# A change to a kernel

A Trainium2 kernel in raw Bass. Each change is traced through the code before it is run; then its result is given, and at the end why.

## The inputs

The reference program's inputs, by name, type and shape:

~~~text
x: float32 [8, 100, 512]
ctx_2048: float32 [8, 361, 512]
g_xattn: float32 [1]
g_ffn: float32 [1]
L0_xattn_Wq: float32 [512, 512]
L0_xattn_bq: float32 [512]
L0_xattn_Wkv: float32 [512, 1024]
L0_xattn_bkv: float32 [1024]
L0_xattn_Wp: float32 [512, 512]
L0_xattn_bp: float32 [512]
L0_ffn_Wg: float32 [16, 512]
L0_ffn_W1: float32 [16, 352, 512]
L0_ffn_W3: float32 [16, 352, 512]
L0_ffn_W2: float32 [16, 512, 352]
L0_ffn_Ws1: float32 [704, 512]
L0_ffn_Ws3: float32 [704, 512]
L0_ffn_Ws2: float32 [512, 704]
~~~

## The kernel

This version passes the check below. Parts that the changes do not touch are left out, as marked.

~~~python
import math
from contextlib import ExitStack
import concourse.bass as bass
from concourse import mybir
def gated_xattn_moe_kernel(
    nc: bass.Bass,
    x: bass.AP,
    ctx_t: bass.AP,
    g_xattn: bass.AP,
    g_ffn: bass.AP,
    wq: bass.AP,
    bq: bass.AP,
    wkv: bass.AP,
    bkv: bass.AP,
    wp: bass.AP,
    bp: bass.AP,
    wg_t: bass.AP,
    w_up: bass.AP,
    w_down: bass.AP,
    out: bass.AP,
):
    f32, bf16, i16 = mybir.dt.float32, mybir.dt.bfloat16, mybir.dt.int16
    u8, u16 = mybir.dt.uint8, mybir.dt.uint16
    ALU, ACT, AX = mybir.AluOpType, mybir.ActivationFunctionType, mybir.AxisListType
    P = 128
    NTOK, D = x.shape
    DC = D // P
    NKEY = ctx_t.shape[2]
    H, HD = 16, 32
    HG = P // HD
    NG = H // HG
    T = (NTOK + P - 1) // P
    TAIL = NTOK - (T - 1) * P
    KT = (NKEY + P - 1) // P
    KPAD = KT * P
    PAIRS = NKEY // 2
    PC = (PAIRS + P - 1) // P
    PPAD = PC * P
    VPAD = 2 * PPAD
    E = wg_t.shape[2]
    EX = w_up.shape[0]
    INTER = w_up.shape[2] // (2 * DC)
    IC = w_down.shape[2] // D
    IW = [min(P, INTER - P * c) for c in range(IC)]
    EG, TOPG, TOPK = 4, 2, 4
    SHARED = EX - E
    MAXT = (NTOK * TOPK - E) // P + E + 1
    MINT = NTOK * TOPK // P
    SU = SHARED * T
    PRE = 9
    POST = SU - PRE
    def shared_step(u):
        if u < PRE - T:
            return 0, u
        return (1, u - (PRE - T)) if u < PRE else (0, u - T)
    ADDED = [0, 4, 10, 16, 4 * T]
    POS_STEP = 3
    POS, TOT = 0, T * E
    LN_EPS = 1e-5
    QSCALE = 1.0 / math.sqrt(HD)
    LOG255 = math.log(255.0)
    BANK = 512
    NB = 3
    BLOCK_W = [PAIRS // NB + (1 if i < PAIRS % NB else 0) for i in range(NB)]
    BLOCK_A = [sum(BLOCK_W[:i]) for i in range(NB)]
    MAX_SPANS, MAX_BANK = [[(0, 0), (1, 0)], [(0, 1)], [(0, 2), (1, 1)], [(1, 2)]], [0, 2]
    EXP_SPANS, EXP_BANK = [[(0, i), (1, i)] for i in range(NB)], [3, 5]
    NM, NE, OUT_BANK = len(MAX_SPANS), len(EXP_SPANS), 7
    ctx = ExitStack()
    with ctx:
        def sb(name, shape, dt):
            return ctx.enter_context(nc.sbuf_tensor(name, shape, dt))
        def sem(name):
            return ctx.enter_context(nc.semaphore(name))
        key_parts = nc.dram_tensor("key_parts", [KPAD, H * P], bf16, kind="Internal").ap()
        expert_in = nc.dram_tensor("expert_in", [(MAXT + 1) * P, D], f32, kind="Internal").ap()
        expert_out = nc.dram_tensor("expert_out", [(MAXT + 1) * P, D], f32, kind="Internal").ap()
        ZEROED = [(expert_in, a) for a in range(MAXT + 1)]
        ZEROED += [(expert_out, a) for a in range(MINT, MAXT + 1)]
        arena_a = sb("arena_a", [P, DC * KPAD + 3 * DC * D], f32)
        arena_b = sb("arena_b", [P, 4608], f32)
        x_sb = sb("x_sb", [P, T, D], f32)
        bias_rows = sb("bias_rows", [P, 3, D], f32)
        bv_col = sb("bv_col", [P, NG], f32)
        xt = sb("xt", [P, T * D], f32)
        q_t = sb("q_t", [P, H, T * P], bf16)
        v_q = sb("v_q", [P, 2 * PC, D], bf16)
# ... lines 88 to 92 left out
        ident = sb("ident", [P, P], f32)
# ... lines 94 to 145 left out
        before = sb("before", [P, E, E], f32)
        before_g = sb("before_g", [P, EG, EG], f32)
        ps = ctx.enter_context(nc.psum_tensor("ps", [P, 8, BANK], f32))
# ... lines 149 to 151 left out
        def bf_view(a, cols):
            return arena_a[:, a:a + cols // 2].bitcast(bf16)
# ... lines 154 to 157 left out
        NK = len(k_t)
# ... lines 159 to 161 left out
        def p_room(words):
            at[0] += words
            return arena_a[:, at[0] - words:at[0]]
        p_u8 = [p_room(PPAD // 2).bitcast(u8) for _ in range(NP8)]
        pt_u8 = [p_room(PPAD // 2).bitcast(u8) for _ in range(NT8)]
        p_t = [p_room(PPAD).bitcast(bf16).rearrange("p (c q) -> p c q", q=P) for _ in range(NPT)]
        UPC, DNC = 2 * DC * INTER, IC * D
        SLOT = UPC + DNC
        RING = 3
        def slot_for(n):
            return 0 if n == 0 else 1 + (n - 1) % RING
        x_rows = xt[:, 0:2 * D].rearrange("p (b d) -> p b d", b=2)
        xe_t = xt[:, 2 * D:4 * D].rearrange("p (b k q) -> p b k q", b=2, k=DC)
        y_rows = xt[:, 4 * D:6 * D].rearrange("p (b d) -> p b d", b=2)
        xn = arena_b[:, 0:T * D].rearrange("p (t d) -> p t d", t=T)
        v_f = arena_b[:, 0:KPAD]
        v_i = arena_b[:, KPAD:KPAD + PPAD].bitcast(i16).rearrange("p (j i) -> p j i", j=2)
        v_b = arena_b[:, KPAD:KPAD + PPAD].bitcast(bf16)
        v_fs = [v_f, xt[:, 0:KPAD]]
        x_t = xt[:, :].rearrange("p (k q) -> p k q", k=DC)
        attn = xt[:, :].rearrange("p (t d) -> p t d", t=T)
        zero_tile = xt[:, KPAD:KPAD + D]
        q_f32 = q_t[:, :, :].rearrange("p h q -> p (h q)").bitcast(f32)
        attn_t = q_f32[:, 0:DC * T * P].rearrange("p (k q) -> p k q", k=DC)
        x2_t = q_f32[:, DC * T * P:2 * DC * T * P].rearrange("p (k q) -> p k q", k=DC)
        y_sb = v_q[:, :, :].rearrange("p c d -> p (c d)").bitcast(f32)[:, 0:T * D].rearrange("p (t d) -> p t d", t=T)
        wp_sb = w_qkv[:, 0, :, :]
        h_act = proj_f
        h_mul = proj_d
        h_t = proj_r
# ... lines 192 to 199 left out
        NGATHER = 8
# ... lines 201 to 203 left out
        CTX_PIECE = 6 * P
# ... lines 205 to 209 left out
        s_xn = sem("normed_ready")
# ... lines 211 to 258 left out
        s_rows = sem("token_rows_ready")
        s_slots = sem("slots_ready")
        s_zero = sem("zeros_ready")
        s_ztile = sem("zero_tile_ready")
        s_xz = sem("expert_in_zeroed")
        s_scat = [sem(f"tokens_scattered_{j}") for j in range(TOPK)]
        s_win = [sem(f"weights_in_{i}") for i in range(RING + 1)]
        s_wready = sem("expert_weights_ready")
        s_xr = [sem("expert_rows_in_0"), sem("expert_rows_in_1")]
        s_xtr = sem("expert_rows_transposes_done")
        s_xec = sem("expert_rows_transposed_copied")
        s_h = sem("up_products_done")
        s_silu = sem("silu_done")
        s_hm = sem("hidden_ready")
        s_htr = sem("hidden_transposes_done")
        s_ht = sem("hidden_transposed_copied")
        s_y = sem("down_product_done")
        s_ya = sem("down_product_read")
        s_ys = [sem("expert_rows_out_0"), sem("expert_rows_out_1")]
# ... lines 278 to 285 left out
        s_sp = sem("sp_waits_passed")
        def rows_in(s, q):
            return 16 * (s // 2 + 1) if isinstance(s, int) else (s - q) * 8 + 16
        NV = (NKEY + BANK - 1) // BANK
        LEAD = 3
        NP = T + KT
        def spread(a, shape):
            return a.unsqueeze(2).to_broadcast(shape)
        GT = HG * (T - 1) + 1
        NTILE = NG * GT
        LAST = (NG - 1) * GT
        HEADWISE = (HG - 2) * (T - 1)
        LAST_PLACES = [(NG - 1, (NG - 1) * HG + i // (T - 1), i % (T - 1)) for i in range(HEADWISE)]
# ... lines 299 to 302 left out
        def tile_place(n):
            if n >= LAST:
                return LAST_PLACES[n - LAST]
            g, r = divmod(n, GT)
            return (g, None, T - 1) if r == GT - 1 else (g, g * HG + r // (T - 1), r % (T - 1))
        COMPLETE = [LAST + LAST_PLACES.index((NG - 1, H - 1, t)) for t in range(T - 1)]
        LAST_TAIL = LAST + LAST_PLACES.index((NG - 1, None, T - 1))
        INV_LAG = 3
        INV_ORDER = sorted([(n, t) for t, n in enumerate(COMPLETE)] + [(LAST_TAIL, None)], key=lambda a: a[0])
        block = ctx.enter_context(nc.Block())
        @block.sync
        def _(sp):
            for t in range(T):
                rows = P if t < T - 1 else TAIL
                if t == T - 1:
                    sp.wait_ge(s_pad, 1)
                sp.dma_start(x_sb[0:rows, t, :], x[t * P:t * P + rows, :]).then_inc(s_x[t], 16)
                if t == 1:
                    sp.dma_start(w_qkv[:, 0, :, :], wq.rearrange("(k p) n -> p k n", p=P)).then_inc(s_wq, 16)
# ... lines 322 to 343 left out
            KQ = 4
            KROWS = KPAD // KQ
            def load_key_rows(head, r):
                sp.dma_start_transpose(k_t[head % NK][:, r * KROWS:(r + 1) * KROWS].unsqueeze(1),
                                       key_parts[r * KROWS:(r + 1) * KROWS, head * P:(head + 1) * P]
                                       ).then_inc(s_kt[head % NK], 16)
            def load_keys(head):
                for r in range(KQ):
                    load_key_rows(head, r)
            def transpose_values(g):
                sp.wait_ge(s_vb, g + 1)
                sp.dma_start_transpose(v_q[:, :, g * P:(g + 1) * P], v_b).then_inc(s_vq, 16)
            GROUP_AT = {NV * (g + 1) + LEAD: g for g in range(NG)}
            for kt in range(KT):
                sp.wait_ge(s_parts, kt + 1)
                if kt < 2:
                    sp.wait_ge(s_fourth, kt + 1)
                sp.dma_start(key_parts[kt * P:(kt + 1) * P, :],
                             parts[:, (T + kt) % 2].rearrange("p h g d -> p (h g d)")).then_inc(s_kp[(T + kt) % 2], 16)
                if kt == 0:
                    sp.wait_ge(s_ztile, 1)
                for rows, a in ZEROED[len(ZEROED) * kt // KT:len(ZEROED) * (kt + 1) // KT]:
                    sp.dma_start(rows[a * P:(a + 1) * P, :], zero_tile).then_inc(s_xz, 16)
                if kt in GROUP_AT and kt < KT - 1:
                    transpose_values(GROUP_AT[kt])
            sp.wait_ge(s_kp[T % 2], 16 * ((KT + 1) // 2))
            sp.wait_ge(s_kp[(T + 1) % 2], 16 * (KT // 2))
            sp.wait_ge(s_proj, NP)
            load_keys(0)
            for g in range(NG - 1):
                if NV * (g + 1) + LEAD >= KT - 1:
                    transpose_values(g)
# ... lines 376 to 378 left out
            def transpose_p(n):
                sp.wait_ge(s_exp, NE * (n + 1))
                if n >= NT8:
                    sp.wait_ge(s_conv, n - NT8 + 1)
                sp.dma_start_transpose(pt_u8[n % NT8].bitcast(u16).rearrange("p (c q) -> p c q", q=P),
                                       p_u8[n % NP8].bitcast(u16)).then_inc(s_pt[n % NT8], 16)
            for n in range(NTILE):
                g, head, t = tile_place(n)
# ... lines 387 to 400 left out
            def load_weights(n):
                slot = slot_for(n)
                sp.dma_start(arena_a[:, slot * SLOT:slot * SLOT + UPC], w_up[n]).then_inc(s_win[slot], 16)
                sp.dma_start(arena_a[:, slot * SLOT + UPC:(slot + 1) * SLOT], w_down[n]).then_inc(s_win[slot], 16)
            def weights_ready(n):
                sp.wait_ge(s_win[slot_for(n)], 32 * (1 if n == 0 else (n - 1) // RING + 1))
                sp.sem_inc(s_wready, 1)
# ... lines 408 to 415 left out
            for n in range(4, EX):
# ... lines 417 to 420 left out
                else:
                    if leaves == SHARED:
                        sp.wait_ge(s_slots, 1)
                    e = leaves - SHARED
                    sp.wait_ge(s_y, sp.value_load(end_step[0:1, e:e + 1], min_val=1, max_val=PRE + MAXT))
                    sp.sem_inc(s_sp, 1)
                load_weights(n)
            weights_ready(EX - 2)
            weights_ready(EX - 1)
            for t in range(T):
                rows = P if t < T - 1 else TAIL
                sp.wait_ge(s_store, t + 1)
                sp.dma_start(out[t * P:t * P + rows, :], y_sb[0:rows, t, :]).then_inc(s_done, 16)
            sp.wait_ge(s_done, 16 * T)
        @block.tensor
        def _(pe):
            mm = nc.tensor.matmul
            def transpose_tile(src, t, done, copied, base, bank=0):
                if t >= 2:
                    pe.wait_ge(copied, base + t - 1)
                for k in range(DC):
                    last = nc.tensor.transpose(ps[:, bank + t % 2, k * P:(k + 1) * P],
                                               src[:, t, k * P:(k + 1) * P], ident[:, :])
                last.then_inc(done, 1)
            def project(j):
                if j == 0:
# ... lines 447 to 455 left out
                for k in range(DC):
                    src = x_t[:, k, j * P:(j + 1) * P] if j < T else ctx_sb[:, k, (j - T) * P:(j - T + 1) * P]
                    last = mm(ps[:, 2 + j % 2, :], src, w_qkv[:, 0 if j < T else 1, k, :],
                              start=(k == 0), stop=(k == DC - 1))
                last.then_inc(s_proj, 1)
            pe.wait_ge(s_ident, 1)
            for t in range(T):
                pe.wait_ge(s_xn, t + 1)
                transpose_tile(xn, t, s_tr, s_xt, 0)
                if t in (1, 2):
# ... lines 466 to 501 left out
            def for_max(n, j):
                if not 0 <= n < NTILE:
                    return
                g, head, t = tile_place(n)
                if t == 0 and j == 0:
                    pe.wait_ge(s_kt[head % NK], 16 * 4 * (head // NK + 1))
                c = NM * n + j
                if c >= 2:
                    pe.wait_ge(s_max, c - 1)
                products(n, MAX_SPANS[j], MAX_BANK[c % 2]).then_inc(s_qa, 1)
            def for_exp(n, j):
                if not 0 <= n < NTILE:
                    return
                c = NE * n + j
                if c >= 2:
                    pe.wait_ge(s_exp, c - 1)
                products(n, EXP_SPANS[j], EXP_BANK[c % 2]).then_inc(s_qb, 1)
            def weigh_values(n):
                if not 0 <= n < NTILE:
                    return
                g, head, t = tile_place(n)
                a, w = (g * P, P) if head is None else (head * HD, HD)
                pe.wait_ge(s_conv, n + 1)
                if n:
                    pe.wait_ge(s_ao, n)
                for c in range(2 * PC):
                    last = mm(ps[:, OUT_BANK, 0:w], p_t[n % NPT][:, c, :], v_q[:, c, a:a + w],
                              start=(c == 0), stop=(c == 2 * PC - 1))
                last.then_inc(s_av, 1)
            pe.wait_ge(s_qt[0], 16 * ((T + 1) // 2))
            pe.wait_ge(s_qt[1], 16 * (T // 2))
# ... lines 533 to 552 left out
            def turn_attention(t):
                if t < T - 1:
                    pe.wait_ge(s_attn, t + 1)
                else:
                    pe.wait_ge(s_tout, 16 * HG)
                transpose_tile(attn, t, s_otr, s_ot, 0)
            def project_out(t):
                pe.wait_ge(s_ot, t + 1)
                if t >= 2:
                    pe.wait_ge(s_x1, t - 1)
                for k in range(DC):
                    last = mm(ps[:, 2 + t % 2, :], attn_t[:, k, t * P:(t + 1) * P], wp_sb[:, k, :],
                              start=(k == 0), stop=(k == DC - 1))
                last.then_inc(s_out, 1)
            def turn_normed(t):
                pe.wait_ge(s_xn, T + t + 1)
                transpose_tile(xn, t, s_tr, s_xt, T, 5)
            def route(r):
                pe.wait_ge(s_xt, T + r + 1)
                for k in range(DC):
                    last = mm(ps[:, 4, r * E:(r + 1) * E], x2_t[:, k, r * P:(r + 1) * P], wg_sb[:, k, :],
                              start=(k == 0), stop=(k == DC - 1))
                return last
# ... lines 576 to 606 left out
            def positions():
                pe.wait_ge(s_sel, 1)
                flat = lambda a: a.rearrange("p t e -> p (t e)")
                mm(ps[:, 0, POS:POS + T * E], upper[:, :], flat(sel[:, :, :]), start=True, stop=False)
                mm(ps[:, 0, POS:POS + T * E], ones[:, :], flat(sel_before[:, :, :]), start=False, stop=True)
                mm(ps[:, 0, TOT:TOT + E], ones[:, :], sel_total[:, :], start=True, stop=True).then_inc(s_pos, 1)
            def up(src, col, q, w):
                for k in range(DC):
                    last = mm(ps[:, 1 + 2 * q + w, 0:INTER], src(k),
                              arena_a[:, bass.ds(col + (w * DC + k) * INTER, INTER)],
                              start=(k == 0), stop=(k == DC - 1))
                return last
            def transpose_hidden(u, q):
                pe.wait_ge(s_hm, u + 1)
                if not isinstance(u, int) or u >= 1:
                    pe.wait_ge(s_ht, u)
                for c in range(IC):
                    last = nc.tensor.transpose(ps[0:IW[c], 5, c * P:(c + 1) * P],
                                               h_mul[:, q, c * P:c * P + IW[c]], ident[:, :])
                last.then_inc(s_htr, 1)
            def down(u, col, q):
                pe.wait_ge(s_ht, u + 1)
                if not isinstance(u, int) or u >= 2:
                    pe.wait_ge(s_ya, u - 1)
                for c in range(IC):
                    last = mm(ps[:, 6 + q, :], h_t[0:IW[c], q, c * P:(c + 1) * P],
                              arena_a[0:IW[c], bass.ds(col + UPC + c * D, D)], start=(c == 0), stop=(c == IC - 1))
                last.then_inc(s_y, 1)
            def transpose_rows(s, q):
                pe.wait_ge(s_xr[q], rows_in(s, q))
                if not isinstance(s, int) or s >= 1:
                    pe.wait_ge(s_xec, s)
                for k in range(DC):
                    last = nc.tensor.transpose(ps[:, 0, k * P:(k + 1) * P], x_rows[:, q, k * P:(k + 1) * P],
                                               ident[:, :])
                last.then_inc(s_xtr, 1)
            def shared(u, number, t, column_of, column_before):
                q = u % 2
                src = lambda k: x2_t[:, k, t * P:(t + 1) * P]
                if u >= 2:
                    pe.wait_ge(s_hm, number - 1)
                up(src, column_of, q, 0)
                if u:
                    transpose_hidden(number - 1, 1 - q)
                up(src, column_of, q, 1).then_inc(s_h, 1)
                if u:
                    down(number - 1, column_before, 1 - q)
            for u in range(PRE):
                part, t = shared_step(u)
                if u == POS_STEP:
                    positions()
                if u in (0, PRE - T):
                    pe.wait_ge(s_wready, part + 1)
                shared(u, u, t, part * SLOT, shared_step(max(u - 1, 0))[0] * SLOT)
            transpose_rows(0, 0)
            def column(s):
                return pe.value_load(weight_col[0:1, bass.ds(s, 1)], min_val=SLOT, max_val=RING * SLOT)
            def needed(s):
                return pe.value_load(weight_need[0:1, bass.ds(s, 1)], min_val=1, max_val=EX)
            def routed(s, q, col, need, col_before, look_up):
                u = PRE + s
                src = lambda k: xe_t[:, q, k, :]
                pe.wait_ge(s_wready, need)
                pe.wait_ge(s_xec, s + 1)
                pe.wait_ge(s_hm, u - 1)
                b = (PRE + q) % 2
                up(src, col, b, 0)
                found = look_up()
                transpose_hidden(u - 1, 1 - b)
                up(src, col, b, 1).then_inc(s_h, 1)
                transpose_rows(s + 1, 1 - q)
                down(u - 1, col_before, 1 - b)
                return found
            def pair(b, first):
                s0, s1 = b * 2, b * 2 + 1
                before = shared_step(PRE - 1)[0] * SLOT if first else column(s0 - 1)
                c0, need0 = column(s0), needed(s0)
                c1, need1 = routed(s0, 0, c0, need0, before, lambda: (column(s1), needed(s1)))
                routed(s1, 1, c1, need1, c0, lambda: None)
            pe.wait_ge(s_slots, 1)
# ... lines 687 to 696 left out
        def _(act):
            chain = [0]
            def link(ins):
                chain[0] += 1
                ins.then_inc(s_act, 1)
                act.wait_ge(s_act, chain[0])
            def copy_transposed(t, done, count, copied, dst, bank=0):
                act.wait_ge(done, count + t + 1)
                src = ps[:, bank + t % 2, :].rearrange("p (k q) -> p k q", k=DC)
                nc.scalar.copy(dst[:, :, t * P:(t + 1) * P], src).then_inc(copied, 1)
            def root(n, t):
                act.wait_ge(s_var, (n - 1) * T + t + 1)
                nc.scalar.activation(std[:, t:t + 1], std[:, t:t + 1], ACT.Sqrt).then_inc(s_std, 1)
            for t in range(T + 1):
# ... lines 711 to 714 left out
            def copy_values(v):
                g, c = divmod(v, NV)
                w = min(BANK, NKEY - c * BANK)
                act.wait_ge(s_vps, v + 1)
                if c == 0 and g >= 2:
                    act.wait_ge(s_vi, g - 1)
                nc.scalar.activation(v_fs[g % 2][:, c * BANK:c * BANK + w], ps[:, 4 + v % 2, 0:w], ACT.Identity,
                                     bias=bv_col[:, g:g + 1]).then_inc(s_vf, 1)
            act.wait_ge(s_small, 16 * 7)
            for kt in range(KT):
                j = T + kt
                act.wait_ge(s_kd, kt + 1)
                if kt < 2:
                    act.wait_ge(s_qt[j % 2], 16 * ((T + 1 - j % 2) // 2))
                else:
                    act.wait_ge(s_kp[j % 2], 16 * (kt // 2))
                nc.scalar.copy(parts[:, j % 2, :, 0, :], proj_d[:, j % 2, :].rearrange("p (h d) -> p h d", h=H)
                               ).then_inc(s_hi, 1)
                if kt > LEAD:
                    copy_values(kt - LEAD - 1)
                act.wait_ge(s_rest, kt + 1)
                nc.scalar.copy(parts[:, j % 2, :, 1, :], proj_r[:, j % 2, :].rearrange("p (h d) -> p h d", h=H)
                               ).then_inc(s_mid, 1)
            for v in range(KT - LEAD - 1, NG * NV):
                copy_values(v)
            act.wait_ge(s_small, 16 * 7)
            nc.scalar.activation(gates[:, :], gates[:, :], ACT.Tanh).then_inc(s_gate, 1)
            def exps(n):
                g, head, t = tile_place(n)
                step_of, sums = ((tail_step[:, g:g + 1], tail_sums[:, g, :]) if head is None else
                                 (q_step[:, head, t:t + 1], exp_sums[:, head, t, :]))
                act.wait_ge(s_bias, n + 1)
                if n >= NP8:
                    act.wait_ge(s_pt[(n - NP8) % NT8], 16 * ((n - NP8) // NT8 + 1))
                for j in range(NE):
                    a, w = BLOCK_A[j], BLOCK_W[j]
                    act.wait_ge(s_qb, NE * n + j + 1)
                    bank = EXP_BANK[(NE * n + j) % 2]
                    halves = p_u8[n % NP8].rearrange("p (i j) -> p j i", j=2)
# ... lines 754 to 756 left out
            def keep_output(n):
                g, head, t = tile_place(n)
                act.wait_ge(s_av, n + 1)
                if head is not None:
                    last = nc.scalar.copy(attn[:, t, head * HD:(head + 1) * HD], ps[:, OUT_BANK, 0:HD])
                else:
                    for j in range(HG):
                        own = slice(j * HD, (j + 1) * HD)
                        last = nc.scalar.copy(attn_tail[own, g, :], ps[own, OUT_BANK, own])
                last.then_inc(s_ao, 1)
            act.wait_ge(s_buf, NP8 + 1)
            act.wait_ge(s_tail, 16 * HG)
            for n in range(NTILE):
                exps(n)
                if n == 3:
                    act.wait_ge(s_vi, NG)
                if n >= 3:
                    keep_output(n - 3)
            def copy_attention(t):
                copy_transposed(t, s_otr, 0, s_ot, attn_t)
# ... lines 777 to 784 left out
            for t in range(T + 2):
# ... lines 786 to 789 left out
                else:
                    copy_transposed(t - 2, s_tr, T, s_xt, x2_t, 5)
            act.wait_ge(s_lgc, 1)
            nc.scalar.activation(score[:, :, :], logit[:, :, :], ACT.Exp).then_inc(s_sc, 1)
            def silu(u, q):
                act.wait_ge(s_h, u + 1)
                nc.scalar.activation(h_act[:, q, 0:INTER], ps[:, 1 + 2 * q, 0:INTER], ACT.Silu).then_inc(s_silu, 1)
            def copy_hidden(u, q):
                act.wait_ge(s_htr, u + 1)
                for c in range(IC):
                    last = nc.scalar.copy(h_t[0:IW[c], q, c * P:(c + 1) * P], ps[0:IW[c], 5, c * P:(c + 1) * P])
                last.then_inc(s_ht, 1)
            def copy_rows(s, q):
                act.wait_ge(s_xtr, s + 1)
                nc.scalar.copy(xe_t[:, q, :, :], ps[:, 0, :].rearrange("p (k q) -> p k q", k=DC)).then_inc(s_xec, 1)
            act.wait_ge(s_xz, 16 * len(ZEROED))
            for u in range(PRE):
                if u:
                    copy_hidden(u - 1, (u - 1) % 2)
                silu(u, u % 2)
            copy_rows(0, 0)
            def routed(s, q):
                copy_hidden(PRE + s - 1, (PRE + q + 1) % 2)
                silu(PRE + s, (PRE + q) % 2)
                copy_rows(s + 1, 1 - q)
            act.wait_ge(s_slots, 1)
            pairs = act.value_load(n_pairs[0:1, 0:1], min_val=(MINT + 1) // 2, max_val=MAXT // 2)
            with act.Fori(0, pairs) as b:
                for q in range(2):
                    routed(b * 2 + q, q)
            for u in range(PRE, SU):
                copy_hidden(pairs * 2 + u - 1, (u - 1) % 2)
                silu(pairs * 2 + u, u % 2)
            copy_hidden(pairs * 2 + SU - 1, 1)
        @block.vector
        def _(dve):
            v = nc.vector
            chain = [0]
            def link(ins):
                chain[0] += 1
                ins.then_inc(s_dve, 1)
                dve.wait_ge(s_dve, chain[0])
            def layer_norm(n, prepare):
                for t in range(T + 1):
                    if t < T:
                        prepare(t)
                        link(v.bn_stats(stats[:, t, :], x_sb[:, t, :]))
                        link(v.bn_aggr(mean_var[:, t, :], stats[:, t, :]))
                        v.tensor_scalar_add(std[:, t:t + 1], mean_var[:, t, 1:2], LN_EPS).then_inc(s_var, 1)
                    if t:
                        dve.wait_ge(s_std, (n - 1) * T + t)
                        link(v.reciprocal(std[:, t - 1:t], std[:, t - 1:t]))
                        v.tensor_scalar(xn[:, t - 1, :], x_sb[:, t - 1, :], mean_var[:, t - 1, 0:1],
                                        std[:, t - 1:t], ALU.subtract, ALU.mult).then_inc(s_xn, 1)
            layer_norm(1, lambda t: dve.wait_ge(s_x[t], 16))
            def bound_values(v_):
                g, c = divmod(v_, NV)
                w = min(BANK, NKEY - c * BANK)
                vals = v_fs[g % 2]
                dve.wait_ge(s_vf, v_ + 1)
                v.tensor_reduce(v_part[:, c:c + 1], vals[:, c * BANK:c * BANK + w], AX.X, ALU.max,
                                apply_absolute_value=True).then_inc(s_vmax, 1)
            def quantise_values(g):
                vals = v_fs[g % 2]
# ... lines 854 to 908 left out
            for i in range(NP8):
                v.memset(p_u8[i].bitcast(f32)[:, NKEY // 4:PPAD // 2], 0.0).then_inc(s_buf, 1)
            dve.wait_ge(s_xz, 16 * len(ZEROED))
            v.memset(attn[:, T - 1, :], 0.0).then_inc(s_buf, 1)
            dve.wait_ge(s_buf, NP8 + 1)
            dve.wait_ge(s_tail, 16 * HG)
            link(v.tensor_scalar(neg_tail_step[:, :], tail_step[:, :], -1.0, None, ALU.mult))
            def invert(inv, sums):
                link(v.tensor_reduce(inv, sums, AX.X, ALU.add))
                v.reciprocal(inv, inv).then_inc(s_inv, 1)
            def invert_tile(t):
                dve.wait_ge(s_exp, NE * (COMPLETE[t] + 1))
                invert(inv_sum[:, :, t], exp_sums[:, :, t, :])
            def invert_tails():
                dve.wait_ge(s_exp, NE * (LAST_TAIL + 1))
                invert(tail_inv[:, :], tail_sums[:, :, :])
            def maximum(n, j):
                blocks = MAX_SPANS[j]
                w = BLOCK_W[blocks[0][1]]
                dve.wait_ge(s_qa, NM * n + j + 1)
                bank = MAX_BANK[(NM * n + j) % 2]
                v.tensor_reduce(span_max[:, n % 2, j:j + 1], ps[:, bank:bank + len(blocks), 0:w], AX.XY, ALU.max
                                ).then_inc(s_max, 1)
# ... lines 932 to 963 left out
            def residual(t):
                dve.wait_ge(s_out, t + 1)
                link(v.tensor_tensor(proj_f[:, 0, :], ps[:, 2 + t % 2, :], bias_rows[:, 2, :], ALU.add))
                v.scalar_tensor_tensor(x_sb[:, t, :], proj_f[:, 0, :], gates[:, 0:1], x_sb[:, t, :],
                                       ALU.mult, ALU.add).then_inc(s_x1, 1)
                dve.wait_ge(s_x1, t + 1)
# ... lines 970 to 974 left out
            def compare(a, n, tmp, eq):
                shape = [P, T, n, n]
                other, own = a.unsqueeze(2).to_broadcast(shape), a.unsqueeze(3).to_broadcast(shape)
                link(v.tensor_tensor(tmp, other, own, ALU.is_gt))
                link(v.tensor_tensor(eq, other, own, ALU.is_equal))
            def ranks(dst, n, mask, tmp, eq):
                link(v.tensor_tensor(eq, eq, mask.unsqueeze(1).to_broadcast([P, T, n, n]), ALU.mult))
                link(v.tensor_tensor(tmp, tmp, eq, ALU.add))
                link(v.tensor_reduce(dst, tmp, AX.X, ALU.add))
# ... lines 984 to 1003 left out
            def compare_experts():
                compare(logit[:, :, :], E, rank_tmp, rank_eq)
            def rank_experts():
                ranks(rank[:, :, :], E, before[:, :, :], rank_tmp, rank_eq)
            def select():
                link(v.tensor_scalar(sel[:, :, :], rank[:, :, :], TOPK - 0.5, None, ALU.is_lt))
                link(v.tensor_scalar(sel[:, T - 1, :], sel[:, T - 1, :], valid[:, 0:1], None, ALU.mult))
                link(v.memset(sel_before[:, 0, :], 0.0))
                for t in range(1, T):
                    link(v.tensor_tensor(sel_before[:, t, :], sel_before[:, t - 1, :], sel[:, t - 1, :], ALU.add))
                v.tensor_tensor(sel_total[:, :], sel_before[:, T - 1, :], sel[:, T - 1, :], ALU.add).then_inc(s_sel, 1)
            def weigh_ranks():
                for j in range(TOPK):
                    link(v.scalar_tensor_tensor(pick[:, :, :], rank[:, :, :], float(j), score[:, :, :],
                                                ALU.is_equal, ALU.mult))
                    link(v.tensor_reduce(weight_j[:, j, :], pick[:, :, :], AX.X, ALU.add))
# ... lines 1020 to 1042 left out
            def place_weights():
                shape = [P, MAXT, E]
                link(v.tensor_tensor(past[:, :, :], end_tile[:, :].unsqueeze(1).to_broadcast(shape),
                                     tile_no[:, :].unsqueeze(2).to_broadcast(shape), ALU.is_le))
                link(v.tensor_reduce(tile_expert[:, :], past[:, :, :], AX.X, ALU.add))
                link(v.tensor_scalar(tile_expert[:, :], tile_expert[:, :], float(E - 1), None, ALU.min))
                link(v.tensor_scalar(weight_need[:, :], tile_expert[:, :], float(SHARED + 1), None, ALU.add))
                link(v.tensor_scalar(weight_col[:, :], tile_expert[:, :], 1.0 / RING, None, ALU.mult))
                link(v.tensor_scalar(tile_tmp[:, :], weight_col[:, :], -float(RING), float(SHARED), ALU.mult, ALU.add))
                link(v.tensor_tensor(tile_tmp[:, :], tile_tmp[:, :], tile_expert[:, :], ALU.add))
                v.tensor_scalar(weight_col[:, :], tile_tmp[:, :], float(SLOT), None, ALU.mult).then_inc(s_slots, 1)
            def gate(u, q):
                dve.wait_ge(s_silu, u + 1)
                if not isinstance(u, int) or u >= 2:
                    dve.wait_ge(s_htr, u - 1)
                v.tensor_tensor(h_mul[:, q, 0:INTER], ps[:, 2 + 2 * q, 0:INTER], h_act[:, q, 0:INTER],
                                ALU.mult).then_inc(s_hm, 1)
            def keep_shared(u, number):
                part, t = shared_step(u)
                dve.wait_ge(s_y, number + 1)
                if u < PRE and (part == 0 or t >= PRE - T):
                    v.tensor_copy(y_sb[:, t, :], ps[:, 6 + u % 2, :]).then_inc(s_ya, 1)
                else:
                    dve.wait_ge(s_ya, number)
                    v.tensor_tensor(y_sb[:, t, :], ps[:, 6 + u % 2, :], y_sb[:, t, :], ALU.add).then_inc(s_ya, 1)
            def keep_routed(s, q, stored):
                dve.wait_ge(s_y, PRE + s + 1)
                if stored is not None:
                    dve.wait_ge(s_ys[q], stored)
                v.tensor_copy(y_rows[:, q, :], ps[:, 6 + (PRE + q) % 2, :]).then_inc(s_ya, 1)
# ... lines 1073 to 1093 left out
            def keep_pair(b, first):
                gate(PRE + b * 2, PRE % 2)
                keep_routed(b * 2 - 1, 1, None if first else (b - 1) * 16)
                gate(PRE + b * 2 + 1, (PRE + 1) % 2)
                keep_routed(b * 2, 0, b * 16)
# ... lines 1099 to 1101 left out
            def add_gathered(n):
                t, j = divmod(n, TOPK)
                rows = P if t < T - 1 else TAIL
                dve.wait_ge(s_gat[n % NGATHER], 16 * (n // NGATHER + 1))
                if j:
                    dve.wait_ge(s_comb, n)
                v.scalar_tensor_tensor(y_sb[0:rows, t, :], gathered[0:rows, n % NGATHER, :],
                                       weight_j[0:rows, j, t:t + 1], y_sb[0:rows, t, :],
                                       ALU.mult, ALU.add).then_inc(s_comb, 1)
            def finish(t, kept):
                rows = P if t < T - 1 else TAIL
                dve.wait_ge(s_comb, (t + 1) * TOPK)
                dve.wait_ge(s_ya, kept)
                v.scalar_tensor_tensor(y_sb[0:rows, t, :], y_sb[0:rows, t, :], gates[0:rows, 1:2],
                                       x_sb[0:rows, t, :], ALU.mult, ALU.add).then_inc(s_store, 1)
            added, finished = 0, 0
            for k in range(POST):
# ... lines 1119 to 1126 left out
                if added < ADDED[k]:
                    dve.wait_ge(s_ya, pairs * 2 + u)
                while added < ADDED[k]:
                    add_gathered(added)
                    added += 1
                    if added == (finished + 1) * TOPK and finished <= u - 1 - T:
                        finish(finished, pairs * 2 + u)
                        finished += 1
            dve.wait_ge(s_comb, T * TOPK)
            keep_shared(SU - 1, pairs * 2 + SU - 1)
            for t in range(finished, T):
                finish(t, pairs * 2 + SU)
        @block.gpsimd
        def _(pool):
            p = nc.gpsimd
            p.memset(x_sb[:, T - 1, :], 0.0).then_inc(s_pad, 1)
            p.memset(ctx_sb[:, :, NKEY:KPAD], 0.0).then_inc(s_pool, 1)
            p.memset(ident[:, :], 0.0).then_inc(s_pool, 1)
            pool.wait_ge(s_pool, 2)
            p.affine_select(out=ident[:, :], in_=ident[:, :], compare_op=ALU.not_equal, fill=1.0, base=0,
# ... lines 1147 to 1159 left out
            p.affine_select(out=valid[:, :], in_=ones[:, 0:1], compare_op=ALU.is_gt, fill=0.0, base=TAIL,
                            pattern=[[0, 1]], channel_multiplier=-1).then_inc(s_zero, 1)
            p.iota(iota_i[:, :], [[1, MAXT]], base=0, channel_multiplier=0).then_inc(s_zero, 1)
            pool.wait_ge(s_zero, 2)
            p.tensor_copy(tile_no[:, :], iota_i[:, :]).then_inc(s_zero, 1)
            pool.wait_ge(s_zero, 3)
            p.tensor_scalar(thresholds[:, :], tile_no[:, 1:T], float(P), None, ALU.mult).then_inc(s_pool, 1)
            pool.wait_ge(s_proj, T)
            p.memset(zero_tile, 0.0).then_inc(s_ztile, 1)
            for kt in range(KT):
                j = T + kt
# ... lines 1171 to 1182 left out
            def normalise(i, done, t):
                pool.wait_ge(s_inv, i + 1)
                pool.wait_ge(s_ao, done + 1)
                inv = tail_inv[:, :] if t is None else inv_sum[:, :, t]
                p.tensor_scalar(inv, inv, 1e-8, None, ALU.max).then_inc(s_low, 1)
                pool.wait_ge(s_low, i + 1)
                if t is None:
                    p.tensor_tensor(attn_tail, attn_tail, spread(inv, [P, NG, HD]), ALU.mult).then_inc(s_tnorm, 1)
                else:
                    a = attn[:, t, :].rearrange("p (h d) -> p h d", h=H)
                    p.tensor_tensor(a, a, spread(inv, [P, H, HD]), ALU.mult).then_inc(s_attn, 1)
# ... lines 1194 to 1199 left out
                for i, (done, t) in enumerate(INV_ORDER):
                    if n == min(done + 3, max(done, NTILE - 2)):
                        normalise(i, done, t)
                if n == 12:
                    pool.wait_ge(s_wp, 16)
                    pool.wait_ge(s_vi, NG)
                if 12 <= n < 12 + DC:
                    p.tensor_scalar(wp_sb[:, n - 12, :], wp_sb[:, n - 12, :], v_step[:, n - 12:n - 11], None,
                                    ALU.mult).then_inc(s_wps, 1)
            pool.wait_ge(s_rows, 1)
            pool.wait_ge(s_xz, 16 * len(ZEROED))
            for n in range(T * TOPK):
                t, j = divmod(n, TOPK)
                rows = P if t < T - 1 else TAIL
                p.indirect_dma_start(out=expert_in, out_offset=bass.IndirectOffsetOnAxis(ap=slot_i[0:rows, j, t:t + 1], axis=0),
                                     in_=xn[0:rows, t, :], in_offset=None).then_inc(s_scat[j], 16)
            for j in range(TOPK):
                pool.wait_ge(s_scat[j], 16 * T)
            def load_rows(s, q):
                pool.dma_start(x_rows[:, q, :], expert_in[bass.ds(s * P, P), :]).then_inc(s_xr[q], 16)
            def store_rows(s, q):
                pool.wait_ge(s_ya, PRE + s + 1)
                pool.dma_start(expert_out[bass.ds(s * P, P), :], y_rows[:, q, :]).then_inc(s_ys[q], 16)
            load_rows(0, 0)
            load_rows(1, 1)
            pool.wait_ge(s_slots, 1)
            pairs = pool.value_load(n_pairs[0:1, 0:1], min_val=(MINT + 1) // 2, max_val=MAXT // 2)
            def move_pair(b, first):
                for q in range(2):
                    pool.wait_ge(s_xtr, b * 2 + q + 1)
                    load_rows(b * 2 + q + 2, q)
                    if not first:
                        store_rows(b * 2 + q - 2, q)
            move_pair(0, True)
            with pool.Fori(1, pairs) as b:
                move_pair(b, False)
            for q in range(2):
                store_rows(pairs * 2 - 2 + q, q)
            for q in range(2):
                pool.wait_ge(s_ys[q], pairs * 16)
                pool.sem_inc(s_all_out, 1)
            for n in range(T * TOPK):
                t, j = divmod(n, TOPK)
                rows = P if t < T - 1 else TAIL
                if n >= NGATHER:
# ... lines 1245 to 1248 left out
def kernel(**inputs):
# ... lines 1250 to 1253 left out
    P = 128
    a = {k: _np.asarray(v) for k, v in inputs.items()}
    x, ctx = a["x"], a["ctx_2048"]
    D = x.shape[-1]
    DC = D // P
    w1, w3, w2 = a["L0_ffn_W1"], a["L0_ffn_W3"], a["L0_ffn_W2"]
    E, I = w1.shape[:2]
# ... lines 1261 to 1263 left out
    IC = (I + P - 1) // P
    def up(w):
        return w.reshape(-1, I, DC, P).transpose(0, 3, 2, 1)
    def down(w):
        full = _np.zeros((w.shape[0], IC * P, D), w.dtype)
        full[:, :I] = w.transpose(0, 2, 1)
        return full.reshape(-1, IC, P, D).transpose(0, 2, 1, 3)
# ... lines 1271 to 1289 left out
    args = [nc.dram_tensor(f"in_{k}", v.shape, _mybir.dt.from_np(v.dtype), kind="ExternalInput").ap()
            for k, v in laid.items()]
    args.append(nc.dram_tensor("out_0", laid["x"].shape, _mybir.dt.float32, kind="ExternalOutput").ap())
# ... lines 1293 to 1296 left out
~~~

## The check

Each version is built for the chip and then run in the instruction-level simulator with its race detector on. The run must end, and the outputs must be finite and agree with the reference within bounds. A version can fail by a data race, a semaphore race, a deadlock, NaN or inf, wrong values, a read of memory that it has not written, or a refusal by the build. The simulator fills memory that was never written with NaN and refuses most reads of bytes that still belong to an earlier tile.

## Change 1, to the kernel above

~~~diff
--- before.py
+++ after.py
@@ -73,7 +73,7 @@
         def sem(name):
             return ctx.enter_context(nc.semaphore(name))
         key_parts = nc.dram_tensor("key_parts", [KPAD, H * P], bf16, kind="Internal").ap()
-        expert_in = nc.dram_tensor("expert_in", [(MAXT + 1) * P, D], f32, kind="Internal").ap()
+        expert_in = nc.dram_tensor("expert_in", [(MAXT + 1) * P, 2 * D], u16, kind="Internal").ap()
         expert_out = nc.dram_tensor("expert_out", [(MAXT + 1) * P, D], f32, kind="Internal").ap()
         ZEROED = [(expert_in, a) for a in range(MAXT + 1)]
         ZEROED += [(expert_out, a) for a in range(MINT, MAXT + 1)]
@@ -170,7 +170,8 @@
         RING = 3
         def slot_for(n):
             return 0 if n == 0 else 1 + (n - 1) % RING
-        x_rows = xt[:, 0:2 * D].rearrange("p (b d) -> p b d", b=2)
+        x_rows = xt[:, 0:2 * D].bitcast(u16).rearrange("p (b c) -> p b c", b=2)
+        x_turned = xt[:, 6 * D:7 * D].bitcast(u16).rearrange("p (r q) -> p r q", q=P)
         xe_t = xt[:, 2 * D:4 * D].rearrange("p (b k q) -> p b k q", b=2, k=DC)
         y_rows = xt[:, 4 * D:6 * D].rearrange("p (b d) -> p b d", b=2)
         xn = arena_b[:, 0:T * D].rearrange("p (t d) -> p t d", t=T)
@@ -179,6 +180,7 @@
         v_b = arena_b[:, KPAD:KPAD + PPAD].bitcast(bf16)
         v_fs = [v_f, xt[:, 0:KPAD]]
         x_t = xt[:, :].rearrange("p (k q) -> p k q", k=DC)
+        xn_halves = xt[:, :].bitcast(u16).rearrange("p (t h d) -> p t h d", t=T, h=2)
         attn = xt[:, :].rearrange("p (t d) -> p t d", t=T)
         zero_tile = xt[:, KPAD:KPAD + D]
         q_f32 = q_t[:, :, :].rearrange("p h q -> p (h q)").bitcast(f32)
@@ -265,7 +267,8 @@
         s_win = [sem(f"weights_in_{i}") for i in range(RING + 1)]
         s_wready = sem("expert_weights_ready")
         s_xr = [sem("expert_rows_in_0"), sem("expert_rows_in_1")]
-        s_xtr = sem("expert_rows_transposes_done")
+        s_half = sem("normed_halves_parted")
+        s_turn = sem("expert_rows_turned")
         s_xec = sem("expert_rows_transposed_copied")
         s_h = sem("up_products_done")
         s_silu = sem("silu_done")
@@ -363,7 +366,8 @@
                 if kt == 0:
                     sp.wait_ge(s_ztile, 1)
                 for rows, a in ZEROED[len(ZEROED) * kt // KT:len(ZEROED) * (kt + 1) // KT]:
-                    sp.dma_start(rows[a * P:(a + 1) * P, :], zero_tile).then_inc(s_xz, 16)
+                    sp.dma_start(rows[a * P:(a + 1) * P, :],
+                                 zero_tile.bitcast(u16) if rows is expert_in else zero_tile).then_inc(s_xz, 16)
                 if kt in GROUP_AT and kt < KT - 1:
                     transpose_values(GROUP_AT[kt])
             sp.wait_ge(s_kp[T % 2], 16 * ((KT + 1) // 2))
@@ -632,14 +636,6 @@
                     last = mm(ps[:, 6 + q, :], h_t[0:IW[c], q, c * P:(c + 1) * P],
                               arena_a[0:IW[c], bass.ds(col + UPC + c * D, D)], start=(c == 0), stop=(c == IC - 1))
                 last.then_inc(s_y, 1)
-            def transpose_rows(s, q):
-                pe.wait_ge(s_xr[q], rows_in(s, q))
-                if not isinstance(s, int) or s >= 1:
-                    pe.wait_ge(s_xec, s)
-                for k in range(DC):
-                    last = nc.tensor.transpose(ps[:, 0, k * P:(k + 1) * P], x_rows[:, q, k * P:(k + 1) * P],
-                                               ident[:, :])
-                last.then_inc(s_xtr, 1)
             def shared(u, number, t, column_of, column_before):
                 q = u % 2
                 src = lambda k: x2_t[:, k, t * P:(t + 1) * P]
@@ -658,7 +654,6 @@
                 if u in (0, PRE - T):
                     pe.wait_ge(s_wready, part + 1)
                 shared(u, u, t, part * SLOT, shared_step(max(u - 1, 0))[0] * SLOT)
-            transpose_rows(0, 0)
             def column(s):
                 return pe.value_load(weight_col[0:1, bass.ds(s, 1)], min_val=SLOT, max_val=RING * SLOT)
             def needed(s):
@@ -674,7 +669,6 @@
                 found = look_up()
                 transpose_hidden(u - 1, 1 - b)
                 up(src, col, b, 1).then_inc(s_h, 1)
-                transpose_rows(s + 1, 1 - q)
                 down(u - 1, col_before, 1 - b)
                 return found
             def pair(b, first):
@@ -799,19 +793,28 @@
                 for c in range(IC):
                     last = nc.scalar.copy(h_t[0:IW[c], q, c * P:(c + 1) * P], ps[0:IW[c], 5, c * P:(c + 1) * P])
                 last.then_inc(s_ht, 1)
-            def copy_rows(s, q):
-                act.wait_ge(s_xtr, s + 1)
-                nc.scalar.copy(xe_t[:, q, :, :], ps[:, 0, :].rearrange("p (k q) -> p k q", k=DC)).then_inc(s_xec, 1)
+            def turn_rows(s, q):
+                act.dma_start_transpose(x_turned, x_rows[:, q, :]).then_inc(s_turn, 16)
+            def join_halves(s, q):
+                act.wait_ge(s_turn, (s + 1) * 16)
+                nc.scalar.copy(xe_t[:, q, :, :].rearrange("p k q -> p (k q)").bitcast(u16)
+                               .rearrange("p (r h) -> p r h", h=2),
+                               x_turned.rearrange("p (h k) q -> p (k q) h", h=2)).then_inc(s_xec, 1)
             act.wait_ge(s_xz, 16 * len(ZEROED))
             for u in range(PRE):
                 if u:
                     copy_hidden(u - 1, (u - 1) % 2)
                 silu(u, u % 2)
-            copy_rows(0, 0)
+            act.wait_ge(s_xr[0], rows_in(0, 0))
+            turn_rows(0, 0)
+            join_halves(0, 0)
             def routed(s, q):
+                act.wait_ge(s_xec, s + 1)
+                act.wait_ge(s_xr[1 - q], rows_in(s + 1, 1 - q))
                 copy_hidden(PRE + s - 1, (PRE + q + 1) % 2)
+                turn_rows(s + 1, 1 - q)
                 silu(PRE + s, (PRE + q) % 2)
-                copy_rows(s + 1, 1 - q)
+                join_halves(s + 1, 1 - q)
             act.wait_ge(s_slots, 1)
             pairs = act.value_load(n_pairs[0:1, 0:1], min_val=(MINT + 1) // 2, max_val=MAXT // 2)
             with act.Fori(0, pairs) as b:
@@ -1206,13 +1209,19 @@
                 if 12 <= n < 12 + DC:
                     p.tensor_scalar(wp_sb[:, n - 12, :], wp_sb[:, n - 12, :], v_step[:, n - 12:n - 11], None,
                                     ALU.mult).then_inc(s_wps, 1)
+            for t in range(T):
+                pool.wait_ge(s_xn, T + t + 1)
+                p.tensor_copy(xn_halves[:, t, :, :],
+                              xn[:, t, :].bitcast(u16).rearrange("p (d h) -> p h d", h=2)).then_inc(s_half, 1)
+            pool.wait_ge(s_half, T)
             pool.wait_ge(s_rows, 1)
             pool.wait_ge(s_xz, 16 * len(ZEROED))
             for n in range(T * TOPK):
                 t, j = divmod(n, TOPK)
                 rows = P if t < T - 1 else TAIL
                 p.indirect_dma_start(out=expert_in, out_offset=bass.IndirectOffsetOnAxis(ap=slot_i[0:rows, j, t:t + 1], axis=0),
-                                     in_=xn[0:rows, t, :], in_offset=None).then_inc(s_scat[j], 16)
+                                     in_=xn_halves[0:rows, t, :, :].rearrange("p h d -> p (h d)"),
+                                     in_offset=None).then_inc(s_scat[j], 16)
             for j in range(TOPK):
                 pool.wait_ge(s_scat[j], 16 * T)
             def load_rows(s, q):
@@ -1226,7 +1235,7 @@
             pairs = pool.value_load(n_pairs[0:1, 0:1], min_val=(MINT + 1) // 2, max_val=MAXT // 2)
             def move_pair(b, first):
                 for q in range(2):
-                    pool.wait_ge(s_xtr, b * 2 + q + 1)
+                    pool.wait_ge(s_turn, (b * 2 + q + 1) * 16)
                     load_rows(b * 2 + q + 2, q)
                     if not first:
                         store_rows(b * 2 + q - 2, q)
~~~

### Trace

1. Hunks in order.
   - `expert_in` becomes u16 `[.., 2 * D]`.
   - `x_rows` becomes a u16 view. `x_turned` is new on `xt[:, 6 * D:7 * D]`.
   - `xn_halves` is new over all of `xt`.
   - `s_xtr` goes. `s_half` and `s_turn` come.
   - The SP zeroing DMA bitcasts its source for `expert_in`.
   - PE loses `transpose_rows` and its three calls, with their writes of PSUM bank 0 and waits on `s_xr` and `s_xec`.
   - ACT gets `turn_rows` (DMA transpose), `join_halves` (u16 copy) and waits on `s_xec` and `s_xr`.
   - Pool gets T copies into `xn_halves`, scatters from them, and waits on `s_turn` before reloading rows.

2. Sizes. `ADDED` has 5 entries indexed by `k in range(POST)`, so POST = 5 fits SU = 14, SHARED = 2, T = 7. A bank holds 512 columns and a product fills `ps[:, 2 + j % 2, :]`, so D = 512 and DC = 4. `xt` has 7 * 512 = 3584 words, so `6 * D:7 * D` (3072..3584) is inside. As u16 that is 1024 = 8 * 128, giving `x_turned` [128, 8, 128]. `x_rows` is 2048 u16 in two blocks of 1024, equal to an `expert_in` row. No new SBUF is allocated.

3. Zeroing. Does `rows is expert_in` hold? `ZEROED` stores the same object that `.ap()` returned, so it does. The source `zero_tile.bitcast(u16)` is 1024 wide against a destination row of 1024. The bitcast keeps the bytes, and zero stays zero.

4. Data layout. `xn[:, t, :].bitcast(u16).rearrange("p (d h) -> p h d", h=2)` puts the low halves at h = 0 and the high halves at h = 1. A scattered row is therefore [h, d], with d = 128k + p. Following the form of the existing `v_b` to `v_q` transpose, column c * 128 + p of row q goes to `[p, c, q]`; here c = 4h + k. `x_turned.rearrange("p (h k) q -> p (k q) h", h=2)` has k stride 128 and q stride 1, which merge to 512 with stride 1, then h stride 512. The output is word r, half h. Word k * 128 + q of `xe_t` gets both halves of element d = 128k + p of token q, which is what the removed PE transposes gave.

5. Does the copy of raw halves through arithmetic engines change them? Both ends are u16, so each value is an integer up to 65535. The Trainium skill (ScalarE page) gives FP32 internal compute, and such integers are exact in fp32. No half is treated as a float, so no NaN pattern arises. The ACT operands are both [128, 512, 2] in SBUF. The Pool copy is [128, 2, 512] on both sides, also in SBUF.

6. Does `xn_halves[:, t]` overwrite `attn[:, t]` while it is still read? Both cover words 512t..512t+511. Pool waits `s_xn` for T + t + 1. That increment follows `residual(t)`, which waits `s_out` for t + 1; `project_out(t)` waits `s_ot` for t + 1, given by ACT after `s_otr`, after the transposes of `attn[:, t]`. For t = 6, PE first waits `s_tout`, so the tail DMAs are also behind it. `zero_tile` readers: DVE waits the full `s_xz` before `memset(attn[:, T - 1, :])`, far before the second norm. The chain closes the overwrite.

7. Are all copied bytes written? `xn[:, 6, :]` is normalised on 128 partitions from `x_sb`, whose last tile was memset before the load. `s_half` reaches 7 before the first scatter; only 0:TAIL rows of tile 6 are scattered, as in the old slice.

8. `x_rows` covers `xn_halves` tiles 0 and 1, `xe_t` 2 and 3, `y_rows` 4 and 5, `x_turned` 6. Could one be overwritten during a scatter? Pool waits `16 * T` on each of four `s_scat` before `load_rows(0, 0)`. ACT waits `s_xr[0]` for 16 before the first turn, hence after all scatters. `join_halves(0, 0)` and, through `s_xec`, PE and `s_y`, the DVE writes of `y_rows` follow too.

9. The ACT loop by hand. Prologue: `s_xr[0]` 16, turn 0, `s_turn` 16, join 0, `s_xec` 1. Routed s = 0: `s_xec` 1, `s_xr[1]` rows_in(1, 1) = 16, turn 1, silu, `s_turn` 32, join into `xe_t[:, 1]`. Routed s = 1: rows_in(2, 0) = 2 * 8 + 16 = 32, the second load of block 0, issued after `s_turn` 16. Middle trip b = 3, q = 0: rows_in(7, 1) = 6 * 8 + 16 = 64, the fourth load of block 1 (1, 3, 5, 7). Last s = 2 * pairs - 1 needs tile 2 * pairs, loaded by the last `move_pair` at q = 0. Pool's last wait on `s_turn` is for 32 * pairs, met by turn 2 * pairs - 1. Counts agree.

10. Reuse of buffers in that loop.
    - `x_turned`: turn s + 1 waits `s_xec` for s + 1, so join s has finished reading.
    - `x_rows[:, q]`: load s + 2 waits `s_turn` for 16(s + 1), the full count of turn s, and turn s + 1 is not issued before join s has waited for that count. Partial DMA increments therefore cannot mix; the Trainium skill (DMA page) warns that two DMAs in flight on one semaphore can.
    - `xe_t[:, 1 - q]`: join s + 1 writes what `up` of s - 1 read. The removed PE transposes used to order this. Now `silu(PRE + s, ..)` on ACT waits `s_h` for PRE + s + 1, the last product of s, and the Trainium skill (TensorE page) states that matmuls complete in program order. The reads of s - 1 are finished.

11. Removed PE waits: does another access lean on them? Bank 0 now ends with `positions`. Banks 1 to 4 keep `s_hm`, bank 5 `s_ht`, banks 6 and 7 `s_ya`. `s_xec` is still waited in PE's `routed`. Lines 687 to 696 of PE are left out; no claim rests on them.

12. Is there a cycle? ACT at s needs load s + 1. Pool reaches it after turn s - 1 and after store s - 4, which needs `s_ya` for PRE + s - 3. The DVE keep of s - 4 needs the gate of s - 3, whose silu ACT has passed; its down product needs the hidden copy of s - 4, also passed. In the prologue ACT blocks on `s_xr[0]` only after silu(PRE - 1), the point where `copy_rows(0, 0)` formerly blocked on the same rows through PE. The new Pool waits on `s_xn` come after every `normalise` and `s_wps` increment. No cycle appears.

13. Two transposing streams? The Trainium skill (DMA page) says that transposes on SP and ACT in flight together corrupt each other. SP's p transposes are consumed through `s_conv` before `weigh_values`, all ahead of the second norm of the last tile, and SP then issues plain DMAs. ACT's transposes start after scatters that depend on that norm. The operands are 2-byte, a multiple of 16 partitions (128) and SBUF destination, as that page requires.

14. Weighing. The riskiest new access is the `join_halves` write of `xe_t[:, 1 - q]`, closed by `act.wait_ge(s_h, u + 1)` in `silu`; next is the reuse of `x_turned`, closed by `act.wait_ge(s_xec, s + 1)`. Remaining doubt lies in left-out views that may share `xt[:, 6 * D:7 * D]`, and in builder acceptance of an ACT transpose inside `Fori`. No fault was found in the printed lines, so the forecast is a pass.

Verdict before the run: it passes the check (chance of passing: 85 in 100).

### Result

The version passed the check. It also gave the right result on a Trainium2 chip.

## Why change 1 passed

A near version failed with a semaphore race:

~~~text
SemaphoreRace: The program ends on core 0 but no engine of the core is ordered after these semaphore increments. Wait for each on core 0 before the program ends (a plain Pool drain also waits for Pool's own DMAs):
  semaphore $191 expert_rows_in_0: Activation (I-8125) (incremented it to 304)
  semaphore $192 expert_rows_in_1: Activation (I-8101) (incremented it to 288)
~~~

From that version to this one (the hunks that bear on the fault; 3 others are left out):

~~~diff
--- before.py
+++ after.py
@@ -793,10 +795,10 @@
                 last.then_inc(s_ht, 1)
             def turn_rows(s, q):
-                act.dma_start_transpose(x_turned[:, q, :, :], expert_in[bass.ds(s * P, P), :]).then_inc(s_xr[q], 16)
+                act.dma_start_transpose(x_turned, x_rows[:, q, :]).then_inc(s_turn, 16)
             def join_halves(s, q):
-                act.wait_ge(s_xr[q], rows_in(s, q))
+                act.wait_ge(s_turn, (s + 1) * 16)
                 nc.scalar.copy(xe_t[:, q, :, :].rearrange("p k q -> p (k q)").bitcast(u16)
                                .rearrange("p (r h) -> p r h", h=2),
-                               x_turned[:, q, :, :].rearrange("p (h k) q -> p (k q) h", h=2)).then_inc(s_xec, 1)
+                               x_turned.rearrange("p (h k) q -> p (k q) h", h=2)).then_inc(s_xec, 1)
             act.wait_ge(s_xz, 16 * len(ZEROED))
             for u in range(PRE):
@@ -804,17 +806,14 @@
                     copy_hidden(u - 1, (u - 1) % 2)
                 silu(u, u % 2)
-            for j in range(TOPK):
-                act.wait_ge(s_scat[j], 16 * T)
+            act.wait_ge(s_xr[0], rows_in(0, 0))
             turn_rows(0, 0)
-            turn_rows(1, 1)
             join_halves(0, 0)
-            act.wait_ge(s_xec, 1)
-            turn_rows(2, 0)
             def routed(s, q):
+                act.wait_ge(s_xec, s + 1)
+                act.wait_ge(s_xr[1 - q], rows_in(s + 1, 1 - q))
                 copy_hidden(PRE + s - 1, (PRE + q + 1) % 2)
+                turn_rows(s + 1, 1 - q)
                 silu(PRE + s, (PRE + q) % 2)
                 join_halves(s + 1, 1 - q)
-                act.wait_ge(s_xec, s + 2)
-                turn_rows(s + 3, 1 - q)
             act.wait_ge(s_slots, 1)
             pairs = act.value_load(n_pairs[0:1, 0:1], min_val=(MINT + 1) // 2, max_val=MAXT // 2)
@@ -1224,12 +1223,24 @@
                                      in_=xn_halves[0:rows, t, :, :].rearrange("p h d -> p (h d)"),
                                      in_offset=None).then_inc(s_scat[j], 16)
+            for j in range(TOPK):
+                pool.wait_ge(s_scat[j], 16 * T)
+            def load_rows(s, q):
+                pool.dma_start(x_rows[:, q, :], expert_in[bass.ds(s * P, P), :]).then_inc(s_xr[q], 16)
             def store_rows(s, q):
                 pool.wait_ge(s_ya, PRE + s + 1)
                 pool.dma_start(expert_out[bass.ds(s * P, P), :], y_rows[:, q, :]).then_inc(s_ys[q], 16)
+            load_rows(0, 0)
+            load_rows(1, 1)
             pool.wait_ge(s_slots, 1)
             pairs = pool.value_load(n_pairs[0:1, 0:1], min_val=(MINT + 1) // 2, max_val=MAXT // 2)
+            def move_pair(b, first):
+                for q in range(2):
+                    pool.wait_ge(s_turn, (b * 2 + q + 1) * 16)
+                    load_rows(b * 2 + q + 2, q)
+                    if not first:
+                        store_rows(b * 2 + q - 2, q)
+            move_pair(0, True)
             with pool.Fori(1, pairs) as b:
-                for q in range(2):
-                    store_rows(b * 2 + q - 2, q)
+                move_pair(b, False)
             for q in range(2):
                 store_rows(pairs * 2 - 2 + q, q)
~~~

The easiest break is at the end of the ACT loop: a row transpose issued ahead whose completion nobody waits for. Here every one is consumed. With `pairs` trips, `turn_rows(s + 1, 1 - q)` reaches tile 2 * pairs, and `join_halves` of that same tile does `act.wait_ge(s_turn, (s + 1) * 16)`, so no ACT DMA is left over.

The near version issued `turn_rows(s + 3, 1 - q)` but joined only up to tile 2 * pairs. Tiles 2 * pairs + 1 and 2 * pairs + 2 were transposed and never awaited. The message fits `pairs` = 17: `expert_rows_in_0` reaches 304 = 16 * 19 (tiles 0, 2, to 36) and `expert_rows_in_1` 288 = 16 * 18 (tiles 1, 3, to 35). The last joins wait for 288 and 272. The deciding rule comes from the message: some engine must be ordered after each DMA's increment before the program ends.

The passing version still has one load ahead: Pool's load of tile 2 * pairs + 1, whose increment no wait on `s_xr` counts. The message says that a plain Pool drain also waits for Pool's own DMAs. Likely such a drain covers this load; the printed lines do not show it. How the near version behaves on a chip was not run.

Within the loop, `act.wait_ge(s_xec, s + 1)` protects `x_turned`, and the `s_h` wait in `silu` protects `xe_t`.

The trace in hindsight. The forecast was right. Steps 9 and 10 decided it, with sound counts for loads, turns and buffer reuse. Step 9 ended at Pool's last wait on `s_turn` and never asked which increments stay unawaited at program end: the ACT transposes are all joined, while Pool's load of tile 2 * pairs + 1 has no wait on `s_xr`. That is the rule the near version broke.

Step 1 is false: "its three calls". The diff removes two calls, `transpose_rows(0, 0)` and `transpose_rows(s + 1, 1 - q)`.

Step 13 leaned on the increment of `s_conv`, which is left out. The pass settles step 14's doubts for this run: the build accepts an ACT transpose inside `Fori`, and no left-out view of `xt` clashed.

To carry over. When a DMA inside a loop moves to another engine or is issued further ahead, count the last tile issued against the last tile awaited, and check that every DMA increment of that engine has a wait that covers it before the program ends; by the message, a plain drain covers leftovers only for Pool's own DMAs.
